# Graph network kernel: earlier row sums in the first convolution, per-column state join in attention, and a new row split in the layer norm

A Trainium2 kernel in raw Bass, reviewed for correctness before it was run.

## The reference

~~~python
import numpy as np
import jax
import jax.numpy as jnp
def _softmax(x, axis=-1):
    return jax.nn.softmax(x, axis=axis)
def _gelu(x):
    return jax.nn.gelu(x, approximate=True)
def _silu(x):
    return jax.nn.silu(x)
def _sigmoid(x):
    return jax.nn.sigmoid(x)
def _layernorm(x, axis=-1, eps=1e-05):
    m = jnp.mean(x, axis=axis, keepdims=True)
    v = jnp.var(x, axis=axis, keepdims=True)
    return (x - m) / jnp.sqrt(v + eps)
def _scatter_add(tgt, idx, src, axis=0):
    return tgt.at[idx].add(src)
def _segment_sum(src, seg, n):
    return jax.ops.segment_sum(src, seg, n)
kernel_name = 'mk_gnn_resnorm_d4_gnn_r64_bd1290'
def setup_inputs(seed: int=0):
    np.random.seed(seed)
    _w = jnp.asarray
    def _rec_inputs():
        import jax
        import jax.numpy as jnp
        _gk = jax.random.key(seed)
        x = -0.000202 + 1 * jax.random.normal(jax.random.fold_in(_gk, 1), (100000, 128), jnp.float32)
        src = jax.random.randint(jax.random.fold_in(_gk, 2), (25000,), 0, 100000, jnp.int32)
        dst = jnp.minimum((100000 * jax.random.uniform(jax.random.fold_in(_gk, 3), (25000,)) ** 2.0).astype(jnp.int32), 99999)
        _o = jnp.argsort(dst, stable=True)
        src = src[_o]
        dst = dst[_o]
        edge_attr_64 = 0.000189758 + 1.00013 * jax.random.normal(jax.random.fold_in(_gk, 12), (25000, 64), jnp.float32)
        return (x, src, dst, edge_attr_64)
    x, src, dst, edge_attr_64 = _rec_inputs()
    def _L0_gnn_setup():
        import jax, jax.numpy as jnp
        import numpy as np
        N, E = (50000, 12500)
        D, DE = (128, 64)
        BN_EPS = 1e-05
        def _bn(h, gamma, beta):
            mu = jnp.mean(h, axis=0)
            var = jnp.var(h, axis=0)
            return (h - mu) * jax.lax.rsqrt(var + BN_EPS) * gamma + beta
        key = jax.random.key(seed)
        ks = jax.random.split(key, 12)
        s = lambda d: 1.0 / np.sqrt(d)
        return {'x': jax.random.normal(ks[0], (N, D), jnp.float32), 'edge_index': jax.random.randint(ks[1], (2, E), 0, N, jnp.int64), 'edge_attr_processed': jax.random.normal(ks[2], (E, DE), jnp.float32), 'We': jax.random.uniform(ks[3], (D, DE), jnp.float32, -s(DE), s(DE)), 'be': jnp.zeros((D,), jnp.float32), 'W1': jax.random.uniform(ks[4], (2 * D, D), jnp.float32, -s(D), s(D)), 'b1': jnp.zeros((2 * D,), jnp.float32), 'g1': jnp.ones((2 * D,), jnp.float32), 'beta1': jnp.zeros((2 * D,), jnp.float32), 'W2': jax.random.uniform(ks[5], (D, 2 * D), jnp.float32, -s(2 * D), s(2 * D)), 'b2': jnp.zeros((D,), jnp.float32), 'g2': jnp.ones((D,), jnp.float32), 'beta2': jnp.zeros((D,), jnp.float32), 'eps': jnp.zeros((), jnp.float32)}
    _L0_gnn_all = _L0_gnn_setup()
    _L0_gnn_in = {k: v for k, v in _L0_gnn_all.items() if k in ('We', 'be', 'W1', 'b1', 'g1', 'beta1', 'W2', 'b2', 'g2', 'beta2', 'eps')}
    del _L0_gnn_all
    def _L1_gnn_setup():
        import jax, jax.numpy as jnp
        import numpy as np
        N = 50000
        E = 12500
        C_IN = 128
        C_OUT = 128
        key = jax.random.key(seed)
        k1, k2, k3 = jax.random.split(key, 3)
        x = jax.random.normal(k1, (N, C_IN), dtype=jnp.float32)
        edge_index = jax.random.randint(k2, (2, E), 0, N, dtype=jnp.int32)
        W = jax.random.normal(k3, (C_OUT, C_IN), dtype=jnp.float32) / np.sqrt(C_IN).astype(np.float32)
        return {'x': x, 'edge_index': edge_index, 'W': W}
    _L1_gnn_all = _L1_gnn_setup()
    _L1_gnn_in = {k: v for k, v in _L1_gnn_all.items() if k in ('W',)}
    del _L1_gnn_all
    def _L2_gnn_setup():
        import jax, jax.numpy as jnp
        import numpy as np
        N_NODES = 100000
        N_EDGES = 9375
        EMB_DIM = 128
        HID_DIM = 128
        key = jax.random.key(seed)
        k1, k2, k3, k4 = jax.random.split(key, 4)
        x = jax.random.normal(k1, (N_NODES, EMB_DIM), dtype=jnp.float32)
        src = jax.random.randint(k2, (N_EDGES,), 0, N_NODES)
        dst = jax.random.randint(k3, (N_EDGES,), 0, N_NODES)
        W = jax.random.normal(k4, (HID_DIM, EMB_DIM), dtype=jnp.float32) / np.sqrt(EMB_DIM).astype(np.float32)
        b = jnp.zeros((HID_DIM,), dtype=jnp.float32)
        return {'x': x, 'W': W, 'b': b, 'src': src, 'dst': dst}
    _L2_gnn_all = _L2_gnn_setup()
    _L2_gnn_in = {k: v for k, v in _L2_gnn_all.items() if k in ('W', 'b')}
    del _L2_gnn_all
    def _L3_gnn_setup():
        import jax, jax.numpy as jnp
        import numpy as np
        N_NODES = 50000
        N_EDGES = 12500
        IN_FEATS = 128
        OUT_FEATS = 32
        NUM_HEADS = 4
        key = jax.random.key(seed)
        k1, k2, k3, k4 = jax.random.split(key, 4)
        feat = jax.random.normal(k1, (N_NODES, IN_FEATS), dtype=jnp.float32)
        W = jax.random.normal(k2, (NUM_HEADS * OUT_FEATS, IN_FEATS), dtype=jnp.float32) * 0.02
        src = jax.random.randint(k3, (N_EDGES,), 0, N_NODES)
        dst = jax.random.randint(k4, (N_EDGES,), 0, N_NODES)
        return {'feat': feat, 'W': W, 'src': src, 'dst': dst}
    _L3_gnn_all = _L3_gnn_setup()
    _L3_gnn_in = {k: v for k, v in _L3_gnn_all.items() if k in ('W',)}
    del _L3_gnn_all
    return {'x': x, 'src': src, 'dst': dst, 'edge_attr_64': edge_attr_64, 'L0_gnn_We': _L0_gnn_in['We'], 'L0_gnn_be': _L0_gnn_in['be'], 'L0_gnn_W1': _L0_gnn_in['W1'], 'L0_gnn_b1': _L0_gnn_in['b1'], 'L0_gnn_g1': _L0_gnn_in['g1'], 'L0_gnn_beta1': _L0_gnn_in['beta1'], 'L0_gnn_W2': _L0_gnn_in['W2'], 'L0_gnn_b2': _L0_gnn_in['b2'], 'L0_gnn_g2': _L0_gnn_in['g2'], 'L0_gnn_beta2': _L0_gnn_in['beta2'], 'L0_gnn_eps': _L0_gnn_in['eps'], 'L1_gnn_W': _L1_gnn_in['W'], 'L2_gnn_W': _L2_gnn_in['W'], 'L2_gnn_b': _L2_gnn_in['b'], 'L3_gnn_W': _L3_gnn_in['W']}
def reference(x, src, dst, edge_attr_64, L0_gnn_We, L0_gnn_be, L0_gnn_W1, L0_gnn_b1, L0_gnn_g1, L0_gnn_beta1, L0_gnn_W2, L0_gnn_b2, L0_gnn_g2, L0_gnn_beta2, L0_gnn_eps, L1_gnn_W, L2_gnn_W, L2_gnn_b, L3_gnn_W):
    import jax
    import jax.numpy as jnp
    def _L0_gnn_ref(x, edge_index, edge_attr_processed, We, be, W1, b1, g1, beta1, W2, b2, g2, beta2, eps):
        import jax, jax.numpy as jnp
        import numpy as np
        N, E = (50000, 12500)
        D, DE = (128, 64)
        BN_EPS = 1e-05
        def _bn(h, gamma, beta):
            mu = jnp.mean(h, axis=0)
            var = jnp.var(h, axis=0)
            return (h - mu) * jax.lax.rsqrt(var + BN_EPS) * gamma + beta
        src, dst = (edge_index[0], edge_index[1])
        msg = jax.nn.relu(x[src] + edge_attr_processed @ We.T + be)
        agg = jax.ops.segment_sum(msg, dst, num_segments=x.shape[0])
        h = (1.0 + eps) * x + agg
        h = jax.nn.relu(_bn(h @ W1.T + b1, g1, beta1)) @ W2.T + b2
        return jax.nn.relu(_bn(h, g2, beta2))
    def _L1_gnn_ref(x, edge_index, W):
        import jax, jax.numpy as jnp
        import numpy as np
        N = 50000
        E = 12500
        C_IN = 128
        C_OUT = 128
        n = x.shape[0]
        row, col = (edge_index[0], edge_index[1])
        deg = jax.ops.segment_sum(jnp.ones((row.shape[0],), x.dtype), row, num_segments=n)
        norm = jax.lax.rsqrt(deg + 1.0)
        x1 = x * norm[:, None]
        agg = jax.ops.segment_sum(x1[col], row, num_segments=n) + x1
        out = norm[:, None] * agg @ W.T
        return out
    def _L2_gnn_ref(x, W, b, src, dst):
        import jax, jax.numpy as jnp
        import numpy as np
        N_NODES = 100000
        N_EDGES = 9375
        EMB_DIM = 128
        HID_DIM = 128
        agg = jax.ops.segment_sum(x[src], dst, num_segments=x.shape[0])
        out = agg @ W.T + b
        return out
    def _L3_gnn_ref(feat, W, src, dst):
        import jax, jax.numpy as jnp
        import numpy as np
        N_NODES = 50000
        N_EDGES = 12500
        IN_FEATS = 128
        OUT_FEATS = 32
        NUM_HEADS = 4
        N = feat.shape[0]
        H, D = (NUM_HEADS, OUT_FEATS)
        ft = (feat @ W.T).reshape(N, H, D)
        ft_src = ft[src]
        ft_dst = ft[dst]
        a = jnp.einsum('ehd,ehd->eh', ft_src, ft_dst) / jnp.sqrt(jnp.float32(D))
        m = jax.ops.segment_max(a, dst, num_segments=N)
        e = jnp.exp(a - m[dst])
        denom = jax.ops.segment_sum(e, dst, num_segments=N)
        sa = e / denom[dst]
        rst = jax.ops.segment_sum(ft_src * sa[:, :, None], dst, num_segments=N)
        rst = rst + feat.reshape(N, -1, D)
        return rst.reshape(N, H * D)
    edge_index = jnp.stack([src, dst])
    x = _layernorm(x + _L0_gnn_ref(x, edge_index, edge_attr_64, L0_gnn_We, L0_gnn_be, L0_gnn_W1, L0_gnn_b1, L0_gnn_g1, L0_gnn_beta1, L0_gnn_W2, L0_gnn_b2, L0_gnn_g2, L0_gnn_beta2, L0_gnn_eps), axis=-1)
    x = _layernorm(x + _L1_gnn_ref(x, edge_index, L1_gnn_W), axis=-1)
    x = _layernorm(x + _L2_gnn_ref(x, L2_gnn_W, L2_gnn_b, src, dst), axis=-1)
    x = _layernorm(x + _L3_gnn_ref(x, L3_gnn_W, src, dst), axis=-1)
    return x
_drawn_inputs = setup_inputs
def setup_inputs(seed=0):
    import zlib
    import numpy as np
    out = dict(_drawn_inputs(seed))
    spreads = {'L0_gnn_be': (0.0, 0.375),
     'L0_gnn_b1': (0.0, 0.8),
     'L0_gnn_g1': (1.0, 0.2),
     'L0_gnn_beta1': (0.0, 0.1),
     'L0_gnn_b2': (0.0, 0.8),
     'L0_gnn_g2': (1.0, 0.2),
     'L0_gnn_beta2': (0.0, 0.1),
     'L2_gnn_b': (0.0, 0.1)}
    factors = {}
    for name, (base, spread) in spreads.items():
        noise = np.random.default_rng([zlib.crc32(name.encode()), seed]).standard_normal(out[name].shape)
        drawn = base * np.exp(spread * noise) if base else spread * noise
        out[name] = jnp.asarray(drawn.astype(out[name].dtype))
    for name, factor in factors.items():
        out[name] = (out[name] * factor).astype(out[name].dtype)
    return out
~~~

## The kernel before

This version passed the check below.

Parts that the change does not touch are left out, as marked.

~~~python
import concourse.bass as bass
from concourse import mybir
from contextlib import ExitStack
FP32 = mybir.dt.float32
BF16 = mybir.dt.bfloat16
I32 = mybir.dt.int32
ALU = mybir.AluOpType
ACT = mybir.ActivationFunctionType
AXX = mybir.AxisListType.X
P = 128
D = 128
J = 8
CHUNK = P * J
W = J * D
HALF = W // 2
GROUP = 2 * P
HEADS = 4
HD = D // HEADS
HS = HD + 1
SUMS = HEADS * HS
STATE = SUMS + HEADS
EPS = 1e-5
LOWEST = -3.0e38
STEP = 14
LOADS = 7
LEAD = 4
ACT_ROWS = 5
def wait(eng, sem, value):
    if isinstance(value, int) and value <= 0:
        return
    eng.wait_ge(sem, value)
class Chain:
    def __init__(self, eng, sem):
        self.eng, self.sem, self.base, self.k = eng, sem, 0, 0
    def mark(self, ins):
        self.k += 1
        ins.then_inc(self.sem, 1)
        return self.base + self.k
    def after(self, ticket):
        self.eng.wait_ge(self.sem, ticket)
    def sync(self):
        self.eng.wait_ge(self.sem, self.base + self.k)
    def enter(self, i, start, per):
        self.fixed = self.base + self.k
        self.base, self.k, self.start, self.per = i * per + (self.fixed - start * per), 0, start, per
    def leave(self, count):
        assert self.k == self.per, f"this loop's body marks {self.k}"
        self.base, self.k = self.fixed + count * self.per, 0
def loop(eng, turns, body, chain=None, per=0):
    body(0)
    with eng.Fori(1, turns - 1) as i:
# ... lines 52 to 56 left out
    body(turns - 1)
def slot_turn(i, k, slots=LOADS):
    return STEP // slots * i + k // slots
def loop_chunks(eng, chunks, body, chain=None, per=0):
# ... lines 61 to 64 left out
def later(chunks, i, k, n):
    if k + n < STEP:
        return i, k + n
    return None if isinstance(i, int) and i == chunks // STEP - 1 else (i + 1, k + n - STEP)
def next_chunk(chunks, i, k):
    return later(chunks, i, k, 1)
def chunk_before(i, k):
# ... lines 72 to 74 left out
def gnn_kernel(nc, x, src, dst, edge_attr, We, be, W1, b1, g1, beta1, W2, b2, g2, beta2, eps,
               WL1, WL2, bL2, WL3, out):
    N = x.shape[0]
    E = src.shape[0]
    DE = edge_attr.shape[1]
    CHUNKS = -(-N // CHUNK)
    TAIL_P = (N - (CHUNKS - 1) * CHUNK) // J
    PAIRS = CHUNKS // 2
    LAST = (CHUNKS // STEP - 1, STEP - 1)
    NPAD = CHUNKS * CHUNK
    EDGE_COLS = -(-E // (4 * P)) * 4
    FULL_P = E // EDGE_COLS
    REM = E - FULL_P * EDGE_COLS
    GROUPS = EDGE_COLS // 2
    EPAIRS = GROUPS // 2
    NCOLS = CHUNKS * J
# ... lines 91 to 93 left out
    def sb(name, shape, dt=FP32):
        return ctx.enter_context(nc.sbuf_tensor(name, shape, dt))
    def dram(name, cols):
        return nc.dram_tensor(name, (NPAD, cols), FP32, kind="Internal").ap()
    h_t, agg1, agg2 = dram("h", D), dram("agg1", D), dram("agg2", D)
    z2_t = nc.dram_tensor("z2_t", (CHUNKS, P, W), FP32, kind="Internal").ap()
# ... lines 100 to 115 left out
    with ctx:
# ... lines 117 to 123 left out
        WLT = [sb(f"WLT{n}", [P, D]) for n in range(3)]
# ... lines 125 to 156 left out
class Scope:
# ... lines 158 to 166 left out
    def sb(self, name, shape, dt=FP32):
        return self.ctx.enter_context(self.nc.sbuf_tensor(f"{self.tag}_{name}", shape, dt))
    def ps(self, name, shape, dt=FP32):
        return self.ctx.enter_context(self.nc.psum_tensor(f"{self.tag}_{name}", shape, dt))
    def sem(self, name):
        self.sems.append(self.nc.alloc_semaphore(f"{self.tag}_{name}"))
# ... lines 173 to 175 left out
def prepare(nc, g):
    N, E, DE = g["N"], g["E"], g["DE"]
    EC, GROUPS, FULL_P, REM, CHUNKS = g["EDGE_COLS"], g["GROUPS"], g["FULL_P"], g["REM"], g["CHUNKS"]
    keys, index, ident = g["keys"], g["index"], g["ident"]
    with Scope(nc, "prep") as sc:
# ... lines 181 to 207 left out
        NPARAM = 16
        @block.sync
        def _(sp):
            with nc.allow_non_contiguous_dma(reason="parameter vectors as columns"):
# ... lines 212 to 219 left out
                for col, vec in (("b2c", "b2"), ("g2c", "g2"), ("beta2c", "beta2")):
                    sp.dma_start(g[col][:, :], g[vec].rearrange("(p b) -> p b", b=1)).then_inc(params_in, 16)
                sp.dma_start(g["bL2_all"][:, :], g["bL2"][None, :].to_broadcast([P, D])).then_inc(params_in, 16)
                sp.dma_start(g["gin_scale"][:, :], g["eps"][None, :].to_broadcast([P, 1])).then_inc(params_in, 16)
                sp.wait_ge(raw_ready, 1)
                for n, name in enumerate(("dst", "src")):
# ... lines 226 to 230 left out
            def load(i, k):
                m, l = STEP * i + k, k % LOADS
                r = g["rows_of"](m)
                wait(sp, h_ready, m - LOADS + 1)
                sp.dma_start(xb[l][0:r, :], g["node_rows"](g["x"], m, r)).then_inc(x_in[l], 16)
            loop_chunks(sp, CHUNKS, load)
        @block.scalar
        def _(act):
            h_v = g["chunked"](g["h_t"])
            act.wait_ge(scale_ready, 1)
            def scale(i, k):
                m, s, l = STEP * i + k, k % 2, k % LOADS
                act.wait_ge(x_in[l], 16 * (slot_turn(i, k) + 1))
                wait(act, stored[s], 16 * slot_turn(i, k, 2))
                nc.scalar.mul(hb[s][:, :], xb[l][:, :], g["gin_scale"][:, 0:1]).then_inc(h_ready, 1)
                act.wait_ge(h_ready, m + 1)
                act.dma_start(g["at"](h_v, m), hb[s][:, :]).then_inc(stored[s], 16)
# ... lines 248 to 251 left out
        def _(pool):
            nc.gpsimd.memset(raw[:, :, :], 0).then_inc(raw_ready, 1)
            nc.gpsimd.memset(g["ones_col"][:, :], 1.0)
            nc.gpsimd.memset(g["eps_col"][:, :], EPS)
            nc.gpsimd.memset(ident[:, :], 1.0)
            nc.gpsimd.memset(later_mask[:, :, :], 1.0)
            nc.gpsimd.memset(no_edge[:, :], float(N)).then_inc(pool_step, 1)
            pool.wait_ge(pool_step, 1)
            nc.gpsimd.affine_select(out=ident[:, :], in_=ident[:, :], compare_op=ALU.is_equal, fill=0.0,
# ... lines 261 to 368 left out
def degrees_and_first_sum(nc, g):
    DE, EC, GROUPS, EPAIRS = g["DE"], g["EDGE_COLS"], g["GROUPS"], g["EPAIRS"]
    FULL_P, REM, E, NCOLS = g["FULL_P"], g["REM"], g["E"], g["NCOLS"]
    keys, index, ident, x, h_t = g["keys"], g["index"], g["ident"], g["x"], g["h_t"]
    with Scope(nc, "l0") as sc:
# ... lines 374 to 413 left out
        def _(pool):
            nc.gpsimd.memset(zero[:, :], 0.0).then_inc(zero_ready, 1)
            pool.wait_ge(zero_ready, 1)
            nc.gpsimd.memset(attr[96:P, :, :], 0.0).then_inc(attr_zero, 1)
            pool.wait_ge(attr_zero, 1)
            nc.gpsimd.iota(columns[:, :], pattern=[[1, max(NCOLS, P)]], base=0, channel_multiplier=0,
# ... lines 420 to 429 left out
            def step(i, k):
# ... lines 431 to 434 left out
                wait(pool, added, 32 * t)
                scatters.wait(sums_ready, t)
                for c in two:
                    pool.indirect_dma_start(h_t, bass.IndirectOffsetOnAxis(ap=oi[s][:, c:c + 1], axis=0),
# ... lines 439 to 444 left out
        def _(pe):
# ... lines 446 to 467 left out
            def step(i, k):
                t, s, r = STEP * i + k, k % 2, k % LOADS
                if next_chunk(GROUPS, i, k):
                    front(*next_chunk(GROUPS, i, k))
                pe.wait_ge(arrived[r], 32 * (slot_turn(i, k) + 1))
                last = nc.tensor.matmul(p_msg[s][:, 0:2 * D], ident[:, :], flat(rows[r]), start=False, stop=True,
                                        skip_group_check=True)
# ... lines 475 to 500 left out
        def _(act):
# ... lines 502 to 512 left out
            def step(i, k):
# ... lines 514 to 518 left out
                wait(act, summed, t - 1)
                nc.scalar.activation(flat(msg[s]), p_msg[s][:, 0:2 * D], ACT.Relu).then_inc(msg_ready, 1)
                act.wait_ge(summed, t + 1)
                wait(act, added, 32 * (t - 1))
# ... lines 523 to 531 left out
        def _(dve):
# ... lines 533 to 537 left out
            def gather_index(i, k):
                t, r = STEP * i + k, k % LOADS
                wait(dve, arrived[r], 32 * slot_turn(i, k))
                nc.vector.tensor_scalar(gi[r][:, :], index[:, bass.ds(t, 1), 2, :].rearrange("p a c -> p (a c)"), 1.0, None, ALU.mult
                                      ).then_inc(gi_ready, 1)
# ... lines 543 to 583 left out
def first_norm(nc, g):
    N, CHUNKS = g["N"], g["CHUNKS"]
    moments, W1T = g["moments"], g["W1T"]
    with Scope(nc, "bn1") as sc:
# ... lines 588 to 607 left out
        def _(sp):
            def load(i, k):
                m, s = STEP * i + k, k % LOADS
                wait(sp, hsum_ready, m - LOADS + 1)
                wait(sp, h_used, m - LOADS + 1)
                sp.dma_start(flat(hb[s]), g["at"](aggv, m)).then_inc(h_in[s], 16)
            loop_chunks(sp, CHUNKS, load)
        @block.vector
        def _(dve):
            def add(i, k):
                m, s = STEP * i + k, k % LOADS
                dve.wait_ge(h_in[s], 16 * (slot_turn(i, k) + 1))
                wait(dve, h_used, m - LOADS + 1)
                nc.vector.tensor_reduce(hsum[s][:, :], hb[s][:, :, :].rearrange("p j f -> p f j"), AXX, ALU.add
# ... lines 622 to 647 left out
        def _(pe):
            def products(i, k):
                m, s = STEP * i + k, k % LOADS
                r = g["rows_of"](m)
                pe.wait_ge(h_in[s], 16 * (slot_turn(i, k) + 1))
                first, final = isinstance(i, int) and m == 0, isinstance(i, int) and m == CHUNKS - 1
                for j in range(J):
# ... lines 655 to 678 left out
def mlp(nc, g):
    CHUNKS, LAST = g["CHUNKS"], g["LAST"]
    W1T, W2T, ident = g["W1T"], g["W2T"], g["ident"]
    with Scope(nc, "mlp") as sc:
# ... lines 683 to 718 left out
        def _(pool):
            nc.gpsimd.memset(zero[:, :], 0.0).then_inc(zero_ready, 1)
            def store(i, k):
                m, s = STEP * i + k, k % 2
# ... lines 723 to 769 left out
        def _(act):
# ... lines 771 to 778 left out
            def evacuate(i, k, q):
# ... lines 780 to 782 left out
                if q == 0:
                    wait(act, stored[s], 16 * slot_turn(i, k, 2))
                    wait(act, z2_counted, u - 2)
                nc.scalar.copy(z2[s][:, q * HALF:(q + 1) * HALF], p_z2[q][:, :]).then_inc(z2_ready, 1)
# ... lines 787 to 796 left out
        def _(pe):
            def turn(i, k, q):
                u = 2 * (STEP * i + k) + q
                l = k % LOADS
                pe.wait_ge(h_in[l], 16 * (slot_turn(i, k) + 1))
                wait(pe, hT_ready, u - 1)
                for n in range(J // 2):
                    j = q * (J // 2) + n
                    last = nc.tensor.transpose(p_hT[q][:, n * P:(n + 1) * P], hb[l][:, j * D:(j + 1) * D], ident[:, :])
                last.then_inc(h_used, 1)
            def first(i, k, q):
                u = 2 * (STEP * i + k) + q
                pe.wait_ge(hT_ready, u + 1)
# ... lines 810 to 832 left out
class NodeNorm:
# ... lines 834 to 848 left out
    def round(self, dve, ch, cur, prev, add_u=None, scale2=None, scale=None):
# ... lines 850 to 886 left out
        if prev:
            wait(dve, self.stored[ps], 16 * slot_turn(*prev, 2))
        row()
        tot, dif, m2 = (self.tmp[:, k, :] for k in range(3))
# ... lines 891 to 926 left out
    def apply_act(self, act, i, k):
        m, s = STEP * i + k, k % 2
        act.wait_ge(self.scale_ready, m + 1)
        wait(act, self.stored[s], 16 * slot_turn(i, k, 2))
        for j in range(J - ACT_ROWS, J):
            last = self.nc.scalar.activation(self.y[s][:, j, :], self.u[s][:, j, :], ACT.Identity,
# ... lines 933 to 940 left out
    def finish(self, act, chunks):
        for s in range(2):
            act.wait_ge(self.stored[s], 8 * chunks)
def flat(b):
    return b[:, :, :].rearrange("p j f -> p (j f)")
def ahead(pairs, i, s):
# ... lines 947 to 949 left out
def first_layer_out(nc, g):
    CHUNKS, LAST = g["CHUNKS"], g["LAST"]
    with Scope(nc, "out1") as sc:
# ... lines 953 to 964 left out
        def _(sp):
            def load(i, k):
# ... lines 967 to 970 left out
                wait(sp, nn.u_ready, m - LOADS + 1)
                sp.dma_start(xb[l][0:r, :], g["node_rows"](g["x"], m, r)).then_inc(x_in[l], 16)
            loop_chunks(sp, CHUNKS, load)
        @block.scalar
        def _(act):
            def relu(i, k):
                m, s, l = STEP * i + k, k % 2, k % LOADS
                act.wait_ge(z_in[l], 16 * (slot_turn(i, k) + 1))
                wait(act, turned, m - 1)
                nc.scalar.activation(rb[s][:, :], zb[l][:, :], ACT.Relu, bias=g["t2"][:, 0:1],
                                     scale=g["a2"][:, 0:1]).then_inc(r_ready, 1)
# ... lines 982 to 996 left out
        def _(pe):
            def step(i, k):
# ... lines 999 to 1001 left out
                for j in range(J):
                    last = nc.tensor.transpose(p_r[s][:, j * D:(j + 1) * D], rb[s][:, j * P:(j + 1) * P],
                                               g["ident"][:, :])
                last.then_inc(turned, 1)
            loop_chunks(pe, CHUNKS, step)
        @block.vector
        def _(dve):
            ch = Chain(dve, nn.step)
            def add(i, k):
                m, s, l = STEP * i + k, k % 2, k % LOADS
                dve.wait_ge(x_in[l], 16 * (slot_turn(i, k) + 1))
                dve.wait_ge(turned, m + 1)
                nn.free_u(dve, m)
                nc.vector.tensor_tensor(flat(nn.u[s]), p_r[s][:, :], xb[l][:, :], ALU.add).then_inc(nn.u_ready, 1)
            def step(i, k):
                prev = chunk_before(i, k)
# ... lines 1018 to 1021 left out
def aggregate(nc, g, tag, table, acc, key_at, gather_kind, owner_kind, clear_state=False):
    EC, GROUPS, EPAIRS = g["EDGE_COLS"], g["GROUPS"], g["EPAIRS"]
    keys, index, ident = g["keys"], g["index"], g["ident"]
    with Scope(nc, "sum_" + tag) as sc:
# ... lines 1026 to 1048 left out
        def _(pool):
            if clear_state:
                nc.gpsimd.memset(fresh[:, :, 0:SUMS], 0.0)
                nc.gpsimd.memset(fresh[:, :, SUMS:STATE], LOWEST).then_inc(fresh_ready, 1)
            gathers, scatters = Turns(pool, sc.tag + "_gathers"), Turns(pool, sc.tag + "_scatters")
            def gather(i, k):
# ... lines 1055 to 1061 left out
            def step(i, k):
# ... lines 1063 to 1066 left out
                wait(pool, added, 32 * t)
                scatters.wait(sums_ready, t)
                for c in two:
                    pool.indirect_dma_start(acc, bass.IndirectOffsetOnAxis(ap=oi[s][:, c:c + 1], axis=0),
# ... lines 1071 to 1076 left out
        def _(pe):
# ... lines 1078 to 1085 left out
            def step(i, k):
# ... lines 1087 to 1089 left out
                pe.wait_ge(eq_ready, t + 1)
                pe.wait_ge(arrived[r], 32 * (slot_turn(i, k) + 1))
                wait(pe, sums_ready, t - 1)
                for c in two:
# ... lines 1094 to 1109 left out
        def _(dve):
            def gather_index(i, k):
                t, r = STEP * i + k, k % LOADS
                wait(dve, arrived[r], 32 * slot_turn(i, k))
                nc.vector.tensor_scalar(gi[r][:, :],
                                      index[:, bass.ds(t, 1), gather_kind, :].rearrange("p a c -> p (a c)"), 1.0, None, ALU.mult
# ... lines 1116 to 1142 left out
def convolve(nc, g, tag, table, acc, result, WT):
    CHUNKS, LAST = g["CHUNKS"], g["LAST"]
    first = tag == "l1"
    with Scope(nc, "conv_" + tag) as sc:
# ... lines 1147 to 1154 left out
        nn = NodeNorm(nc, sc, g)
        x_in = [sc.sem(f"x_in{l}") for l in range(LOADS)]
        a_in = [sc.sem(f"a_in{l}") for l in range(LOADS)]
        g_ready, v_ready, turned, gT_ready, o_ready = (
            sc.sem(n) for n in ("g_ready", "v_ready", "turned", "gT_ready", "o_ready"))
        block = sc.block()
        xv, av, outv = (g["chunked"](t) for t in (table, acc, result))
        @block.sync
        def _(sp):
            def load(i, k):
                m, l = STEP * i + k, k % LOADS
                wait(sp, v_ready, m - LOADS + 1)
                sp.dma_start(flat(xb[l]), g["at"](xv, m)).then_inc(x_in[l], 16)
                if not first:
                    wait(sp, turned, m - LOADS + 1)
                sp.dma_start(flat(ab[l]), g["at"](av, m)).then_inc(a_in[l], 16)
            loop_chunks(sp, CHUNKS, load)
        @block.gpsimd
        def _(pool):
            def step(i, k):
                m, s, l = STEP * i + k, k % 2, k % LOADS
                pool.wait_ge(x_in[l], 16 * (slot_turn(i, k) + 1))
                if first:
                    pool.wait_ge(a_in[l], 16 * (slot_turn(i, k) + 1))
                    wait(pool, turned, m - 1)
                    nc.gpsimd.tensor_tensor(flat(gb[s]), flat(xb[l]), flat(ab[l]), ALU.add
                                            ).then_inc(g_ready, 1)
                    wait(pool, nn.u_ready, m - 1)
                    nc.gpsimd.tensor_tensor(
                        vb[s][:, :, :], xb[l][:, :, :],
                        per_node(g["deg1"], i, k).unsqueeze(2).to_broadcast([P, J, D]), ALU.mult
                        ).then_inc(v_ready, 1)
                else:
                    wait(pool, nn.u_ready, m - 1)
                    nc.gpsimd.tensor_tensor(vb[s][:, :, :], xb[l][:, :, :],
                                            g["bL2_all"][:, :].unsqueeze(1).to_broadcast([P, J, D]), ALU.add
                                            ).then_inc(v_ready, 1)
            loop_chunks(pool, CHUNKS, step)
        @block.tensor
        def _(pe):
            def turn(i, k):
                m, s, l = STEP * i + k, k % 2, k % LOADS
                if first:
                    pe.wait_ge(g_ready, m + 1)
                else:
                    pe.wait_ge(a_in[l], 16 * (slot_turn(i, k) + 1))
                wait(pe, gT_ready, m - 1)
                rows = gb[s] if first else ab[l]
                for j in range(J):
                    last = nc.tensor.transpose(p_g[s][:, j * P:(j + 1) * P], rows[:, j, :], g["ident"][:, :])
                last.then_inc(turned, 1)
            def step(i, k):
                m, s = STEP * i + k, k % 2
                if next_chunk(CHUNKS, i, k):
                    turn(*next_chunk(CHUNKS, i, k))
                pe.wait_ge(gT_ready, m + 1)
                wait(pe, nn.u_ready, m - 1)
# ... lines 1212 to 1218 left out
        def _(act):
            def evacuate(i, k):
                m, s = STEP * i + k, k % 2
                act.wait_ge(turned, m + 1)
                wait(act, o_ready, m - 1)
                nc.scalar.copy(gT[s][:, :], p_g[s][:, :]).then_inc(gT_ready, 1)
# ... lines 1225 to 1239 left out
        def _(dve):
            ch = Chain(dve, nn.step)
            def add(i, k):
# ... lines 1243 to 1245 left out
                nn.free_u(dve, m)
                nc.vector.tensor_tensor(flat(nn.u[s]), p_o[s][:, :], flat(vb[s]), ALU.add).then_inc(nn.u_ready, 1)
            def step(i, k):
                prev = chunk_before(i, k)
# ... lines 1250 to 1254 left out
def attention(nc, g):
    GROUPS, EPAIRS = g["GROUPS"], g["EPAIRS"]
    keys, index, ident, x3_t, state_t, WT = (g[n] for n in ("keys", "index", "ident", "x3_t", "state_t", "WLT"))
    WT = WT[2]
    SCALE = HD ** -0.5
    with Scope(nc, "attn") as sc:
# ... lines 1261 to 1269 left out
        prod = sc.sb("prod", [P, 2, D])
        logit = [sc.sb(f"logit{s}", [P, 2, HEADS]) for s in two]
        shifted = sc.sb("shifted", [P, 2, HEADS, GROUP])
        peak = [sc.sb(f"peak{s}", [P, 2, HEADS]) for s in two]
        gap = [sc.sb(f"gap{s}", [P, 2, HEADS]) for s in two]
        terms = [sc.sb(f"terms{s}", [P, 2, HEADS, HS]) for s in two]
        old = [sc.sb(f"old{s}", [P, 2, STATE]) for s in two]
        new = [sc.sb(f"new{s}", [P, 2, STATE]) for s in two]
        drop = [sc.sb(f"drop{s}", [P, 2, 2, HEADS]) for s in two]
        keep = [sc.sb(f"keep{s}", [P, 2, 2, HEADS]) for s in two]
        part = sc.sb("part", [P, 2, SUMS])
        p_keys = sc.ps("p_keys", [P, 512])
        p_endsT = sc.ps("p_endsT", [P, 512])
        p_ft = sc.ps("p_ft", [P, 512])
        p_logit = sc.ps("p_logit", [P, HEADS, GROUP])
        p_sums = [sc.ps(f"p_sums{s}", [P, 512]) for s in two]
        arrived = [sc.sem(f"arrived{s}") for s in two]
        state_in = [sc.sem(f"state_in{s}") for s in two]
        state_out = sc.sem("state_out")
        names = ("gi_ready", "oi_ready", "keyb_ready", "rows_ready", "eq_ready", "turned", "endsT_ready", "ft_psum",
                 "ft_ready", "logit_ready", "logit_rows", "peak_ready", "weight_ready", "terms_ready", "summed",
                 "drop_ready", "keep_ready", "new_ready", "shift_used", "dve_step", "gap_ready")
        S = {n: sc.sem(n) for n in names}
        block = sc.block()
        def heads(ap):
            return ap.rearrange("p c (h f) -> p c h f", h=HEADS)
        def second_next(i, s):
            return None if isinstance(i, int) and i == EPAIRS - 1 else (i + 1, s)
        @block.gpsimd
        def _(pool):
            gathers, scatters = Turns(pool, sc.tag + "_gathers"), Turns(pool, sc.tag + "_scatters")
            states = Turns(pool, sc.tag + "_states")
            def gather(i, s):
                t = 2 * i + s
                wait(pool, S["turned"], t - 1)
                gathers.wait(S["gi_ready"], t)
                for c in range(4):
                    pool.indirect_dma_start(ends[s][:, c, :], None, x3_t,
                                            bass.IndirectOffsetOnAxis(ap=gi[s][:, c:c + 1], axis=0)
                                            ).then_inc(arrived[s], 16)
            def step(i):
                for s in two:
                    t = 2 * i + s
                    wait(pool, state_out, 32 * t)
                    wait(pool, S["new_ready"], t - 1)
                    states.wait(S["oi_ready"], t)
                    for c in two:
                        pool.indirect_dma_start(old[s][:, c, :], None, state_t,
                                                bass.IndirectOffsetOnAxis(ap=oi[s][:, c:c + 1], axis=0)
                                                ).then_inc(state_in[s], 16)
                    if second_next(i, s):
                        gather(*second_next(i, s))
                    scatters.wait(S["new_ready"], t)
                    for c in two:
                        pool.indirect_dma_start(state_t, bass.IndirectOffsetOnAxis(ap=oi[s][:, 2 + c:3 + c], axis=0),
                                                new[s][:, c, :], None).then_inc(state_out, 16)
            gather(0, 0)
            gather(0, 1)
            loop(pool, EPAIRS, step)
            pool.wait_ge(state_out, 32 * GROUPS)
        @block.tensor
        def _(pe):
            def front(i, s):
                t = 2 * i + s
                pe.wait_ge(S["keyb_ready"], t + 1)
                wait(pe, S["eq_ready"], t)
                for c in two:
                    last = nc.tensor.matmul(p_keys[:, c * P:(c + 1) * P], keyb[s][:, c, :], ident[:, :],
                                            start=True, stop=True)
                last.then_inc(S["rows_ready"], 1)
                pe.wait_ge(arrived[s], 64 * (i + 1))
                wait(pe, S["endsT_ready"], t)
                for c in range(4):
                    last = nc.tensor.transpose(p_endsT[:, c * P:(c + 1) * P], ends[s][:, c, :], ident[:, :])
                last.then_inc(S["turned"], 1)
                pe.wait_ge(S["endsT_ready"], t + 1)
                wait(pe, S["ft_ready"], t)
                for c in range(4):
                    last = nc.tensor.matmul(p_ft[:, c * D:(c + 1) * D], endsT[s][:, c * P:(c + 1) * P], WT[:, :],
                                            start=True, stop=True)
                last.then_inc(S["ft_psum"], 1)
            def middle(i, s):
                t = 2 * i + s
                pe.wait_ge(S["logit_ready"], t + 1)
                wait(pe, S["peak_ready"], t)
                for h in range(HEADS):
                    for c in two:
                        last = nc.tensor.matmul(p_logit[:, h, c * P:(c + 1) * P],
                                                logit[s][:, c, h:h + 1].to_broadcast([P, P]), ident[:, :],
                                                start=True, stop=True)
                last.then_inc(S["logit_rows"], 1)
            def back(i, s):
                t = 2 * i + s
                pe.wait_ge(S["terms_ready"], t + 1)
                wait(pe, S["new_ready"], t - 1)
                for c in two:
                    for k in two:
                        last = nc.tensor.matmul(p_sums[s][:, c * SUMS:(c + 1) * SUMS],
                                                eq[s][:, k, c * P:(c + 1) * P],
                                                terms[s][:, k, :, :].rearrange("p h f -> p (h f)"),
                                                start=(k == 0), stop=(k == 1))
                last.then_inc(S["summed"], 1)
            def step(i):
                for s in two:
                    back(i, s)
                    if ahead(EPAIRS, i, s):
                        middle(*ahead(EPAIRS, i, s))
                    if second_next(i, s):
                        front(*second_next(i, s))
            front(0, 0)
            middle(0, 0)
            front(0, 1)
            loop(pe, EPAIRS, step)
        @block.scalar
        def _(act):
            def front(i, s):
                t = 2 * i + s
                act.wait_ge(S["turned"], t + 1)
                wait(act, S["ft_psum"], t - 1)
                nc.scalar.copy(endsT[s][:, :], p_endsT[:, :]).then_inc(S["endsT_ready"], 1)
                act.wait_ge(S["ft_psum"], t + 1)
                wait(act, S["terms_ready"], t - 1)
                nc.scalar.copy(flat(ft[s]), p_ft[:, :]).then_inc(S["ft_ready"], 1)
            def weigh(i, s):
                t = 2 * i + s
                act.wait_ge(S["gap_ready"], t + 1)
                wait(act, S["summed"], t - 1)
                nc.scalar.activation(terms[s][:, :, :, HD], gap[s][:, :, :], ACT.Exp).then_inc(S["weight_ready"], 1)
            def step(i):
                for s in two:
                    t = 2 * i + s
                    weigh(i, s)
                    act.wait_ge(S["drop_ready"], t + 1)
                    wait(act, S["new_ready"], t - 1)
                    nc.scalar.activation(keep[s][:, :, :, :], drop[s][:, :, :, :], ACT.Exp
                                         ).then_inc(S["keep_ready"], 1)
                    if second_next(i, s):
                        front(*second_next(i, s))
            front(0, 0)
            front(0, 1)
            loop(act, EPAIRS, step)
        @block.vector
        def _(dve):
            ch = Chain(dve, S["dve_step"])
            peaks = Turns(dve, sc.tag + "_peaks")
            def indices(i, s):
                t = 2 * i + s
                wait(dve, arrived[s], 64 * i)
                nc.vector.tensor_scalar(gi[s][:, :].rearrange("p (k c) -> p k c", c=2),
                                      index[:, bass.ds(t, 1), 1:3, :].rearrange("p a k c -> p (a k) c"), 1.0, None, ALU.mult
                                      ).then_inc(S["gi_ready"], 1)
# ... lines 1421 to 1446 left out
            def middle(i, s):
                t = 2 * i + s
                dve.wait_ge(S["eq_ready"], t + 1)
                ch.mark(nc.vector.tensor_scalar(below[:, :, :], eq[s][:, :, :], 1.0, -LOWEST, ALU.subtract, ALU.mult))
                ch.sync()
                dve.wait_ge(S["logit_ready"], t + 1)
                peaks.wait(S["logit_rows"], t)
                for c in two:
                    for h in range(HEADS):
                        last = nc.vector.tensor_tensor_reduce(
                            out=shifted[:, c, h, :], in0=p_logit[:, h, :], in1=below[:, c, :], scale=1.0,
                            scalar=LOWEST, op0=ALU.add, op1=ALU.max, accum_out=peak[s][:, c, h:h + 1])
                last.then_inc(S["peak_ready"], 1)
                dve.wait_ge(S["peak_ready"], t + 1)
                wait(dve, S["weight_ready"], t - 1)
                nc.vector.tensor_tensor(gap[s][:, :, :], logit[s][:, :, :], peak[s][:, :, :], ALU.subtract
                                        ).then_inc(S["gap_ready"], 1)
                dve.wait_ge(S["weight_ready"], t + 1)
                nc.vector.tensor_tensor(terms[s][:, :, :, 0:HD], heads(ft[s][:, 2:4, :]),
                                        terms[s][:, :, :, HD].unsqueeze(3).to_broadcast([P, 2, HEADS, HD]),
                                        ALU.mult).then_inc(S["terms_ready"], 1)
            def join(i, s):
                t = 2 * i + s
                dve.wait_ge(state_in[s], 32 * (i + 1))
                new_max = new[s][:, :, SUMS:STATE]
                ch.mark(nc.vector.tensor_tensor(new_max, old[s][:, :, SUMS:STATE], peak[s][:, :, :], ALU.max))
                ch.sync()
                ch.mark(nc.vector.tensor_tensor(drop[s][:, 0, :, :], old[s][:, :, SUMS:STATE], new_max, ALU.subtract))
                nc.vector.tensor_tensor(drop[s][:, 1, :, :], peak[s][:, :, :], new_max, ALU.subtract
                                        ).then_inc(S["drop_ready"], 1)
                dve.wait_ge(S["keep_ready"], t + 1)
                dve.wait_ge(S["summed"], t + 1)
                p_s = p_sums[s][:, 0:2 * SUMS].rearrange("p (c f) -> p c f", c=2)
                def kept(k):
                    return keep[s][:, k, :, :]
                ch.mark(nc.vector.tensor_tensor(heads(new[s][:, :, 0:SUMS]), heads(old[s][:, :, 0:SUMS]),
                                                kept(0).unsqueeze(3).to_broadcast([P, 2, HEADS, HS]), ALU.mult))
                ch.mark(nc.vector.tensor_tensor(heads(part[:, :, :]), heads(p_s), kept(1).unsqueeze(3).to_broadcast(
                    [P, 2, HEADS, HS]), ALU.mult))
                ch.sync()
                nc.vector.tensor_tensor(new[s][:, :, 0:SUMS], new[s][:, :, 0:SUMS], part[:, :, :], ALU.add
                                        ).then_inc(S["new_ready"], 1)
                dve.wait_ge(S["new_ready"], t + 1)
            def step(i):
                for s in two:
                    if second_next(i, s):
                        indices(*second_next(i, s))
                    if ahead(EPAIRS, i, s):
                        front(*ahead(EPAIRS, i, s))
                        state_indices(*ahead(EPAIRS, i, s))
                    join(i, s)
                    if second_next(i, s):
                        spread(*second_next(i, s))
                    if ahead(EPAIRS, i, s):
                        middle(*ahead(EPAIRS, i, s))
            indices(0, 0)
            indices(0, 1)
            spread(0, 0)
            spread(0, 1)
            state_indices(0, 0)
            front(0, 0)
            middle(0, 0)
            loop(dve, EPAIRS, step, ch, 12)
def last_layer_out(nc, g):
    CHUNKS, LAST = g["CHUNKS"], g["LAST"]
    with Scope(nc, "out4") as sc:
        two = range(2)
        xb = [sc.sb(f"xb{l}", [P, J, D]) for l in range(LOADS)]
        sb_ = [sc.sb(f"state{l}", [P, J, STATE]) for l in range(LOADS)]
        mean_ft = [sc.sb(f"mean_ft{s}", [P, J, D]) for s in two]
        den = sc.sb("den", [P, J, HEADS])
        inv = [sc.sb(f"inv{s}", [P, J, HEADS]) for s in two]
        nn = NodeNorm(nc, sc, g)
        x_in = [sc.sem(f"x_in{l}") for l in range(LOADS)]
        s_in = [sc.sem(f"s_in{l}") for l in range(LOADS)]
        inv_ready, mean_ready = sc.sem("inv_ready"), sc.sem("mean_ready")
        block = sc.block()
        xv, sv = g["chunked"](g["x3_t"]), g["chunked"](g["state_t"])
        @block.sync
        def _(sp):
            def load(i, k):
                m, l = STEP * i + k, k % LOADS
                wait(sp, mean_ready, m - LOADS + 1)
                sp.dma_start(flat(sb_[l]), g["at"](sv, m)).then_inc(s_in[l], 16)
                wait(sp, nn.u_ready, m - LOADS + 1)
                sp.dma_start(flat(xb[l]), g["at"](xv, m)).then_inc(x_in[l], 16)
            loop_chunks(sp, CHUNKS, load)
        @block.gpsimd
# ... lines 1535 to 1559 left out
        def _(dve):
            ch = Chain(dve, nn.step)
            def invert(i, k):
                m, s, l = STEP * i + k, k % 2, k % LOADS
                dve.wait_ge(s_in[l], 16 * (slot_turn(i, k) + 1))
                d = sb_[l][:, :, 0:SUMS].rearrange("p j (h f) -> p j h f", h=HEADS)[:, :, :, HD]
                ch.mark(nc.vector.scalar_tensor_tensor(out=den[:, :, :], in0=d, scalar=0.0, in1=d,
# ... lines 1567 to 1571 left out
            def add(i, k):
                m, s, l = STEP * i + k, k % 2, k % LOADS
                dve.wait_ge(mean_ready, m + 1)
                dve.wait_ge(x_in[l], 16 * (slot_turn(i, k) + 1))
                nn.free_u(dve, m)
                nc.vector.scalar_tensor_tensor(out=flat(nn.u[s]), in0=flat(xb[l]), scalar=2.0, in1=flat(mean_ft[s]),
# ... lines 1578 to 1585 left out
_INS = ['x', 'src', 'dst', 'edge_attr_64', 'L0_gnn_We', 'L0_gnn_be', 'L0_gnn_W1', 'L0_gnn_b1', 'L0_gnn_g1',
        'L0_gnn_beta1', 'L0_gnn_W2', 'L0_gnn_b2', 'L0_gnn_g2', 'L0_gnn_beta2', 'L0_gnn_eps', 'L1_gnn_W',
        'L2_gnn_W', 'L2_gnn_b', 'L3_gnn_W']
def kernel(**inputs):
# ... lines 1590 to 1595 left out
    for name in _INS:
# ... lines 1597 to 1600 left out
        args.append(nc.dram_tensor(f"in_{name}_dram", a.shape, _mybir.dt.from_np(a.dtype), kind="ExternalInput").ap())
    args.append(nc.dram_tensor("out_0_dram", tuple(inputs['x'].shape), _mybir.dt.float32, kind="ExternalOutput").ap())
# ... lines 1603 to 1606 left out
~~~

## The change

The change shortens three serial stretches. In the first convolution, GpSimd computes the sum for the next chunk before it scales the current one, so TensorE can transpose ahead. In attention, the running softmax state is joined one edge column at a time, so that ScalarE's exponentials, VectorE's merge and the write-back of column 0 overlap the work on column 1. The layer norm also moves one more row of each chunk from VectorE to ScalarE through `ACT_ROWS = 6`.

~~~diff
--- before.py
+++ after.py
@@ -23,9 +23,9 @@
 LOWEST = -3.0e38
 STEP = 14
 LOADS = 7
 LEAD = 4
-ACT_ROWS = 5
+ACT_ROWS = 6
 def wait(eng, sem, value):
     if isinstance(value, int) and value <= 0:
         return
     eng.wait_ge(sem, value)
@@ -1170,26 +1170,32 @@
                 sp.dma_start(flat(ab[l]), g["at"](av, m)).then_inc(a_in[l], 16)
             loop_chunks(sp, CHUNKS, load)
         @block.gpsimd
         def _(pool):
-            def step(i, k):
+            def sum_rows(i, k):
                 m, s, l = STEP * i + k, k % 2, k % LOADS
                 pool.wait_ge(x_in[l], 16 * (slot_turn(i, k) + 1))
+                pool.wait_ge(a_in[l], 16 * (slot_turn(i, k) + 1))
+                wait(pool, turned, m - 1)
+                nc.gpsimd.tensor_tensor(flat(gb[s]), flat(xb[l]), flat(ab[l]), ALU.add).then_inc(g_ready, 1)
+            def step(i, k):
+                m, s, l = STEP * i + k, k % 2, k % LOADS
                 if first:
-                    pool.wait_ge(a_in[l], 16 * (slot_turn(i, k) + 1))
-                    wait(pool, turned, m - 1)
-                    nc.gpsimd.tensor_tensor(flat(gb[s]), flat(xb[l]), flat(ab[l]), ALU.add
-                                            ).then_inc(g_ready, 1)
+                    if next_chunk(CHUNKS, i, k):
+                        sum_rows(*next_chunk(CHUNKS, i, k))
                     wait(pool, nn.u_ready, m - 1)
                     nc.gpsimd.tensor_tensor(
                         vb[s][:, :, :], xb[l][:, :, :],
                         per_node(g["deg1"], i, k).unsqueeze(2).to_broadcast([P, J, D]), ALU.mult
                         ).then_inc(v_ready, 1)
                 else:
+                    pool.wait_ge(x_in[l], 16 * (slot_turn(i, k) + 1))
                     wait(pool, nn.u_ready, m - 1)
                     nc.gpsimd.tensor_tensor(vb[s][:, :, :], xb[l][:, :, :],
                                             g["bL2_all"][:, :].unsqueeze(1).to_broadcast([P, J, D]), ALU.add
                                             ).then_inc(v_ready, 1)
+            if first:
+                sum_rows(0, 0)
             loop_chunks(pool, CHUNKS, step)
         @block.tensor
         def _(pe):
             def turn(i, k):
@@ -1283,9 +1289,9 @@
         p_ft = sc.ps("p_ft", [P, 512])
         p_logit = sc.ps("p_logit", [P, HEADS, GROUP])
         p_sums = [sc.ps(f"p_sums{s}", [P, 512]) for s in two]
         arrived = [sc.sem(f"arrived{s}") for s in two]
-        state_in = [sc.sem(f"state_in{s}") for s in two]
+        state_in = [[sc.sem(f"state_in{s}{c}") for c in two] for s in two]
         state_out = sc.sem("state_out")
         names = ("gi_ready", "oi_ready", "keyb_ready", "rows_ready", "eq_ready", "turned", "endsT_ready", "ft_psum",
                  "ft_ready", "logit_ready", "logit_rows", "peak_ready", "weight_ready", "terms_ready", "summed",
                  "drop_ready", "keep_ready", "new_ready", "shift_used", "dve_step", "gap_ready")
@@ -1310,18 +1316,18 @@
             def step(i):
                 for s in two:
                     t = 2 * i + s
                     wait(pool, state_out, 32 * t)
-                    wait(pool, S["new_ready"], t - 1)
+                    wait(pool, S["new_ready"], 2 * (t - 1))
                     states.wait(S["oi_ready"], t)
                     for c in two:
                         pool.indirect_dma_start(old[s][:, c, :], None, state_t,
                                                 bass.IndirectOffsetOnAxis(ap=oi[s][:, c:c + 1], axis=0)
-                                                ).then_inc(state_in[s], 16)
+                                                ).then_inc(state_in[s][c], 16)
                     if second_next(i, s):
                         gather(*second_next(i, s))
-                    scatters.wait(S["new_ready"], t)
                     for c in two:
+                        scatters.wait(S["new_ready"], 2 * t + c)
                         pool.indirect_dma_start(state_t, bass.IndirectOffsetOnAxis(ap=oi[s][:, 2 + c:3 + c], axis=0),
                                                 new[s][:, c, :], None).then_inc(state_out, 16)
             gather(0, 0)
             gather(0, 1)
@@ -1360,9 +1366,9 @@
                 last.then_inc(S["logit_rows"], 1)
             def back(i, s):
                 t = 2 * i + s
                 pe.wait_ge(S["terms_ready"], t + 1)
-                wait(pe, S["new_ready"], t - 1)
+                wait(pe, S["new_ready"], 2 * (t - 1))
                 for c in two:
                     for k in two:
                         last = nc.tensor.matmul(p_sums[s][:, c * SUMS:(c + 1) * SUMS],
                                                 eq[s][:, k, c * P:(c + 1) * P],
@@ -1398,12 +1404,13 @@
             def step(i):
                 for s in two:
                     t = 2 * i + s
                     weigh(i, s)
-                    act.wait_ge(S["drop_ready"], t + 1)
-                    wait(act, S["new_ready"], t - 1)
-                    nc.scalar.activation(keep[s][:, :, :, :], drop[s][:, :, :, :], ACT.Exp
-                                         ).then_inc(S["keep_ready"], 1)
+                    wait(act, S["new_ready"], 2 * (t - 1))
+                    for c in two:
+                        act.wait_ge(S["drop_ready"], 2 * t + c + 1)
+                        nc.scalar.activation(keep[s][:, c, :, :], drop[s][:, c, :, :], ACT.Exp
+                                             ).then_inc(S["keep_ready"], 1)
                     if second_next(i, s):
                         front(*second_next(i, s))
             front(0, 0)
             front(0, 1)
@@ -1466,28 +1473,33 @@
                                         terms[s][:, :, :, HD].unsqueeze(3).to_broadcast([P, 2, HEADS, HD]),
                                         ALU.mult).then_inc(S["terms_ready"], 1)
             def join(i, s):
                 t = 2 * i + s
-                dve.wait_ge(state_in[s], 32 * (i + 1))
-                new_max = new[s][:, :, SUMS:STATE]
-                ch.mark(nc.vector.tensor_tensor(new_max, old[s][:, :, SUMS:STATE], peak[s][:, :, :], ALU.max))
-                ch.sync()
-                ch.mark(nc.vector.tensor_tensor(drop[s][:, 0, :, :], old[s][:, :, SUMS:STATE], new_max, ALU.subtract))
-                nc.vector.tensor_tensor(drop[s][:, 1, :, :], peak[s][:, :, :], new_max, ALU.subtract
-                                        ).then_inc(S["drop_ready"], 1)
-                dve.wait_ge(S["keep_ready"], t + 1)
+                for c in two:
+                    dve.wait_ge(state_in[s][c], 16 * (i + 1))
+                    new_max = new[s][:, c, SUMS:STATE]
+                    ch.mark(nc.vector.tensor_tensor(new_max, old[s][:, c, SUMS:STATE], peak[s][:, c, :], ALU.max))
+                    ch.sync()
+                    ch.mark(nc.vector.tensor_tensor(drop[s][:, c, 0, :], old[s][:, c, SUMS:STATE], new_max,
+                                                    ALU.subtract))
+                    nc.vector.tensor_tensor(drop[s][:, c, 1, :], peak[s][:, c, :], new_max, ALU.subtract
+                                            ).then_inc(S["drop_ready"], 1)
                 dve.wait_ge(S["summed"], t + 1)
-                p_s = p_sums[s][:, 0:2 * SUMS].rearrange("p (c f) -> p c f", c=2)
-                def kept(k):
-                    return keep[s][:, k, :, :]
-                ch.mark(nc.vector.tensor_tensor(heads(new[s][:, :, 0:SUMS]), heads(old[s][:, :, 0:SUMS]),
-                                                kept(0).unsqueeze(3).to_broadcast([P, 2, HEADS, HS]), ALU.mult))
-                ch.mark(nc.vector.tensor_tensor(heads(part[:, :, :]), heads(p_s), kept(1).unsqueeze(3).to_broadcast(
-                    [P, 2, HEADS, HS]), ALU.mult))
-                ch.sync()
-                nc.vector.tensor_tensor(new[s][:, :, 0:SUMS], new[s][:, :, 0:SUMS], part[:, :, :], ALU.add
-                                        ).then_inc(S["new_ready"], 1)
-                dve.wait_ge(S["new_ready"], t + 1)
+                for c in two:
+                    dve.wait_ge(S["keep_ready"], 2 * t + c + 1)
+                    def by_head(ap):
+                        return ap.rearrange("p (h f) -> p h f", h=HEADS)
+                    def kept(n):
+                        return keep[s][:, c, n, :].unsqueeze(2).to_broadcast([P, HEADS, HS])
+                    ch.mark(nc.vector.tensor_tensor(by_head(new[s][:, c, 0:SUMS]), by_head(old[s][:, c, 0:SUMS]),
+                                                    kept(0), ALU.mult))
+                    ch.mark(nc.vector.tensor_tensor(by_head(part[:, c, :]),
+                                                    by_head(p_sums[s][:, c * SUMS:(c + 1) * SUMS]), kept(1),
+                                                    ALU.mult))
+                    ch.sync()
+                    nc.vector.tensor_tensor(new[s][:, c, 0:SUMS], new[s][:, c, 0:SUMS], part[:, c, :], ALU.add
+                                            ).then_inc(S["new_ready"], 1)
+                dve.wait_ge(S["new_ready"], 2 * t + 2)
             def step(i):
                 for s in two:
                     if second_next(i, s):
                         indices(*second_next(i, s))
@@ -1505,9 +1517,9 @@
             spread(0, 1)
             state_indices(0, 0)
             front(0, 0)
             middle(0, 0)
-            loop(dve, EPAIRS, step, ch, 12)
+            loop(dve, EPAIRS, step, ch, 20)
 def last_layer_out(nc, g):
     CHUNKS, LAST = g["CHUNKS"], g["LAST"]
     with Scope(nc, "out4") as sc:
         two = range(2)
~~~

## The check

The check is the build for the chip, then a run in the instruction-level simulator with its race detector on. The run must end, and the outputs must be finite and agree with the reference within bounds. The ways it can end:

A. it passes
B. a data race: two accesses to the same memory (SBUF, PSUM or DRAM) that nothing orders, a PSUM bank conflict among them
C. a semaphore race: a wait that different increments can meet, or an increment or clear that is not ordered with a wait and can change what the wait sees
D. deadlock or hang: instructions wait on each other for ever, whether the build finds the cycle, the simulator stops, or the run times out
E. NaN or inf turns up in an output or on the way
F. wrong values: finite, but they differ from the reference by more than the check allows
G. a read of memory that was never written or still holds another tile's data, or an access out of bounds
H. the build refuses the kernel: no space, an operand or instruction that the hardware rules do not allow, or a check of the builder such as low-precision accumulation
I. the chip stops the program with an error

## The review, before the run

The sizes are N = 100000 and E = 25000. That gives CHUNKS = 98, EDGE_COLS = 196, GROUPS = 98 and EPAIRS = 49.

**Attention, `new_ready`.** It now rises by 2 per group t. Finishing group t-2 leaves it at 2(t-1), and all three reuse waits say `2 * (t - 1)`:
- Pool waits before it refills `old[s]`.
- PE waits before it rewrites `p_sums[s]`.
- ScalarE waits before it rewrites `keep[s]`.

The scatter of column c waits through `scatters.wait(S["new_ready"], 2 * t + c)`. In the old call, `t` meant a count of t+1, so the new one means 2t+c+1, which is what column c's add brings. The arguments run 0, 1, 2, … without a gap, so a `Turns` that keeps a running register gives the same counts. The join ends on `2 * t + 2`.

**`drop_ready` and `keep_ready`.** Each rises twice per group, and both sides wait for `2 * t + c + 1`. The layout becomes [column, kind, head] in writer, exponential and reader alike. ScalarE reads `drop[s][:, 0, :, :]` while VectorE writes column 1, and these are disjoint bytes. `drop[s]` is rewritten two groups later, after VectorE has waited for both keeps.

**`state_in[s][c]`.** Each semaphore receives one DMA of 16 per pair, and the wait is `16 * (i + 1)`. Only one DMA is in flight per semaphore.

**`state_t` in DRAM.** The suspicion is that column 0's scatter could overtake column 1's gather. It cannot: the first `for c in two` loop waits for both `state_in` semaphores before the second loop raises `new_ready`. The next gathers wait for `state_out` at 32t, which needs both scatters of every earlier group. The two scatters of one group were already unordered against each other, so nothing new appears there.

**`new[s]` and `part`.** The scatter reads `new[s][:, 0, :]` while VectorE writes column 1 only. `new[s]` is reused after a gather that itself waited for `state_out`. `part[:, c, :]` is separate per column, and `ch.sync()` stands between its write and the add.

**VectorE marks.** The old join marked 4 and the visible `middle` marks 1. A total of 12 per pair leaves 1 per group in the unseen functions. The new join marks 2·2 + 2·2 = 8, so the total is 2·(8+1+1) = 20, which matches `loop(dve, EPAIRS, step, ch, 20)`.

**Cycles.** ScalarE runs `weigh(t)`, then the keeps. VectorE produces both drops before it waits for `summed` and the keeps. PE's `back(t)` needs `terms_ready` from `middle(t)`, which ran one step earlier. No cycle closes.

**Convolution, first layer.** Pool now runs sum(0), sum(1), v(0), sum(2), v(1), and so on.
- sum(m+1) waits for `turned` at m, so the transpose of chunk m-1 has left that `gb` slot.
- `x_in` and `a_in` for chunk m were awaited in sum(m), before v(m).
- SP refills a slot on `v_ready`. v(m) follows sum(m) on the same in-order queue, so `ab` and `xb` are both free by then; the old order used the same argument.
- PE's turn(m+1) needs sum(m+1), which sits behind v(m-1) and so behind u(m-3). PE issued that product earlier, so there is no deadlock.
- `next_chunk` returns None only at the final chunk. At k = 13 it gives slot 0 of both rings, since 14 divides by 2 and by 7.
- The second-layer branch keeps its own `x_in` wait.

**Shapes and banks.** Each column slice is 132 wide and splits into 4 × 33. `keep[s][:, c, n, :].unsqueeze(2)` broadcasts to [P, 4, 33]. PSUM use is unchanged at seven banks. The arithmetic per element is the same, so numerics should not move.

**Least trust.** `ACT_ROWS = 6` leaves VectorE two rows, and the body of `round` with its `row()` calls is mostly unseen. An unguarded third `row()`, or row marks counted in a fixed `per`, would stop the build. The visible code uses the constant as a parameter (`range(J - ACT_ROWS, J)`), which suggests the rest does too. The unseen VectorE functions `spread`, `state_indices` and `front` could also hold a stale wait on `new_ready`; `state_out` and `summed` are their natural guards.

Chances: A 0.82, B 0.05, C 0.02, D 0.03, E 0.01, F 0.02, G 0.01, H 0.04, I 0.00.

Forecast: A

## The result

The version passed the check.

## Which parts matter

Each of these was run through the same check:

- the change without its part at lines 1364 to 1405 (from `wait(pe, S["new_ready"], t - 1)`) of the kernel before: read memory that it had not written, or went out of bounds ("RuntimeError: Attempt to read data for sbuf tensor attn_drop0 (id: 310) accessed memory that's potentially conflicting with /   - conv_l2_ab1 (line 168, ")

## Why

**The per-column handshake between VectorE and ScalarE.** This is the one place a run decides. VectorE now raises `drop_ready` once per column, so twice per group t, and ScalarE waits for `2 * t + c + 1` before it reads `drop[s][:, c, :, :]`.

In the left-out run the reader kept its old form: `act.wait_ge(S["drop_ready"], t + 1)`, then an exponential over the whole of `drop[s][:, :, :, :]`. For group 0 that wait is 1, which column 0's increment alone meets. Column 1 still needs `dve.wait_ge(state_in[s][c], 16 * (i + 1))`, a maximum and two subtractions. ScalarE therefore reads bytes of `drop[0]` that still belong to an earlier scope, and the message names `attn_drop0` in conflict with `conv_l2_ab1`. The stale `keep_ready` count (one increment per group against waits of 2t+1 and 2t+2) would also have starved VectorE, but the run stopped first at the read.

**The other scaled waits.** That run also put back PE's `wait(pe, S["new_ready"], t - 1)`, but by the code this line cannot explain the failure. VectorE's `step` runs `join` on group t-1 and only then `middle` on group t. So `pe.wait_ge(S["terms_ready"], t + 1)` already implies that the join of t-2 is over.

The same holds for ScalarE's reuse of `keep[s]`, because the new `drop_ready` count comes after the earlier join on the same engine. It holds for Pool's refill of `old[s]` too: `wait(pool, state_out, 32 * t)` needs scatters that waited for `new_ready` at 2t. The factor 2 in these three waits keeps them exact, but another wait covers each. Reverting one alone was not run.

**Gathers of the state.** Each column has its own `state_in[s][c]`, so 16 means that column has landed. On one shared semaphore, a wait for half the count could be met by the other column's engines: the Trainium skill's DMA page says an intermediate count does not tell which bytes have landed. Not run.

**Scatter against gather on `state_t`.** `join` has two loops. The first waits for both columns' `state_in`; only the second raises `new_ready`, which releases a scatter. Merged into one loop, column 0's scatter could be issued while column 1's gather is still in flight on the same table. Not run.

**Marks.** The new join marks 4 + 4 = 8 per group, against 4 before. Two groups per trip raise the count from 12 to 20, as in `loop(dve, EPAIRS, step, ch, 20)`. A stale 12 would meet the assert in `leave`. Not run.

**Convolution.** sum(m+1) waits for `turned` at m, so the transpose of chunk m-1, the last user of that `gb` slot, is done. SP refills `xb` and `ab` on `v_ready`, and v(m) follows sum(m) on GpSimd's queue. In code order sum(m+1) stands behind v(m-1), which waits for u(m-3). PE issues that chunk's product before turn(m+1), so no cycle forms.

**Not settled.** Most of `NodeNorm.round`, `Turns` and several VectorE functions are left out, so only the pass shows that `ACT_ROWS = 6` fits them. No run isolates the convolution, the `state_in` split or the row split.

## On a chip

ScalarE reads both halves of `drop[s][:, c, :, :]` after an increment on the second subtraction only; the first carries a `ch.mark` that ScalarE never waits for, as in the old code. The Trainium skill's VectorE page warns that back-to-back VectorE instructions do not make a result visible to the next one without a semaphore, but gives no measurement of this cross-engine case, so nothing shown settles it on a chip. Whether the new overlap saves time is likewise not shown.

## The review in hindsight

The forecast was right. The step that decided it was pairing every count with its doubled producer: "Each rises twice per group, and both sides wait for `2 * t + c + 1`". The run with that consumer left in its old form confirms that this pairing carries the change. The mark count of 20, worked out from the visible marks and the old total of 12, agrees with the build passing its assert.

There are two small flaws. The review lists the three `2 * (t - 1)` waits as the guards on `old[s]`, `p_sums[s]` and `keep[s]`, without noticing that `state_out`, `terms_ready` and `drop_ready` already imply them. It therefore did not separate the counts the change depends on from those that are merely kept exact.

It also says "The arithmetic per element is the same, so numerics should not move". That holds for the attention join, but `ACT_ROWS = 6` sends one more row per chunk through ScalarE's `ACT.Identity` path, and VectorE's form of that row was not in view. The pass shows any difference stays within bounds.

## What to carry to other kernels

When a producer is split so that it increments a semaphore once per part, rescale every consumer's wait and narrow each consumer's access to the part that its count covers. A whole-tile read behind the old count is released by the first part alone, or on later turns even earlier; here it read bytes that still belonged to an earlier tensor. For each reuse wait, check whether another wait on the same path already implies it, so that review effort goes to the counts nothing else covers. Give each in-flight DMA its own semaphore before waiting for it separately, since a partial count does not say which data has landed.
